# Two-layer graph network message passing with sorted edges and row normalisation

A Trainium2 kernel in raw Bass, and a series of changes to it. Each change is traced through the code, then its result is given.

`setup` loads the constants and edge rows, builds sort keys, transposes edge columns through PSUM and clears `g.acc` on Pool. `sort_rows` runs a compare-exchange network in which VectorE makes minima, maxima and swap masks while ScalarE writes the maxima back. `layer0` has Pool gather node features, VectorE build weighted one-hot tiles, TensorE multiply the two into two `pre` tensors in PSUM, and VectorE add each finished window into `g.acc`. `norm_stage` brings 512 columns of `g.acc` per batch through TensorE, normalises each node's row on VectorE and ScalarE, and has Pool clear the columns for the next layer. Each phase is its own block, and inside a block counting semaphores order the engines.

## The inputs

The reference program's inputs, by name, type and shape:

~~~text
x: float32 [8192, 128]
src: int32 [262144]
dst: int32 [262144]
edge_attr_9: float32 [262144, 9]
edge_weight: float32 [262144]
L0_gnn_W: float32 [128, 128]
L1_gnn_w0: float32 [32, 1, 32]
L1_gnn_w1: float32 [32, 1, 32]
L1_gnn_w2: float32 [32, 1, 32]
L1_gnn_w3: float32 [32, 1, 32]
L1_gnn_w4: float32 [32, 1, 32]
~~~

## The kernel

This version passes the check below. Parts that the changes do not touch are left out, as marked.

~~~python
from contextlib import ExitStack
import numpy as np
import concourse.bass as bass
from concourse import mybir
ALU = mybir.AluOpType
ACT = mybir.ActivationFunctionType
AX_X = mybir.AxisListType.X
F32 = mybir.dt.float32
BF16 = mybir.dt.bfloat16
I32 = mybir.dt.int32
P = 128
D = 128
MUL = 32
NA = 9
ROW_TILES = 16
HALF_TILES = 8
QUAD_TILES = 4
ROW_EDGES = ROW_TILES * P
TABLES = 0
EPS = 1e-5
NEIGHBORS = 10.0
WIN0 = 704
SRC_BITS = 13
KEY_BIT = 30
WIN = 16
QUAD_WIN = 56
GROUP_WIN = 192
TILE_BITS = 6
QUAD_BITS = 8
C_IDENT = 0
C_COEF = C_IDENT + P
C_IOTA = C_COEF + 4 * NA
C_ALL = C_IOTA + WIN0
# ... lines 34 to 63 left out
def gnn_kernel(nc, x, src, dst, attr, weight, w_lin, w_tp, consts, out, tables, x1):
# ... lines 65 to 72 left out
    with ExitStack() as ctx:
        def sb(name, shape, dt):
            return ctx.enter_context(nc.sbuf_tensor(name, shape, dt))
# ... lines 76 to 91 left out
        with ExitStack() as mid:
            def sm(name, shape, dt):
                return mid.enter_context(nc.sbuf_tensor(name, shape, dt))
            g.keys = sm("keys", [P, ROW_EDGES], F32)
            g.w_row = sm("w_row", [P, ROW_EDGES], F32)
            g.gather_id = sm("gather_id", [P, ROW_EDGES + 2 * ROW_TILES], I32)
            g.src_rel = sm("src_rel", [P, ROW_EDGES], F32)
            g.base_f = sm("base_f", [P, g.RN], F32)
            g.base = sm("base", [P, g.RN], I32)
# ... lines 101 to 106 left out
def link_farthest(nc, link, a, b, far, reach, miss, limit):
    link(nc.vector.scalar_tensor_tensor(out=far, in0=a, scalar=-limit / 2.0, in1=b, op0=ALU.add, op1=ALU.subtract))
    link(nc.vector.tensor_reduce(reach, far.rearrange("p a b -> p (a b)"), AX_X, ALU.max, apply_absolute_value=True))
    link(nc.vector.tensor_scalar(miss, reach, limit / 2.0, None, ALU.is_gt))
def set_passes(nc, g, layer, win, passes, on):
    nc.vector.tensor_scalar(g.keep[:, layer:layer + 1], on, -1.0, 1.0, ALU.mult, ALU.add)
    nc.vector.tensor_scalar(g.jump[:, layer:layer + 1], on, float(win), None, ALU.mult)
    nc.vector.tensor_scalar(g.n_pass[:, layer:layer + 1], on, float(passes - 1), 1.0, ALU.mult, ALU.add)
def setup(nc, g, src, dst, weight, w_lin, consts):
    RN, TN = g.RN, g.TN
    with ExitStack() as ctx:
        def sb(name, shape, dt):
            return ctx.enter_context(nc.sbuf_tensor(name, shape, dt))
        def sem(name):
            return ctx.enter_context(nc.semaphore(name))
# ... lines 122 to 131 left out
        some = sb("some", [P, 4], F32)
        some1 = sb("some1", [P, 1], F32)
        pt = ctx.enter_context(nc.psum_tensor("pt", [P, 4, 512], F32))
        pa = ctx.enter_context(nc.psum_tensor("pa", [P, 2, 512], F32))
        consts_in = sem("consts_in")
        rows_in = [sem(f"rows_in{i}") for i in range(3)]
        rows_made = sem("rows_made")
        key_step = sem("key_step")
        ident_made = sem("ident_made")
        split_made = sem("split_made")
        group_done = sem("group_done")
        group_out = sem("group_out")
        miss_made = sem("miss_made")
        miss_sum = sem("miss_sum")
        dve_step = sem("dve_step")
        wt_done = sem("wt_done")
        col_groups = [(which, q) for q in range(4) for which in range(2)]
        n_groups = len(col_groups) + 4
        block = ctx.enter_context(nc.Block())
        @block.sync
        def _(sp):
            sp.dma_start(g.cst[:], consts).then_inc(consts_in, 16)
            sp.dma_start(w_in[:], w_lin).then_inc(consts_in, 16)
            sp.dma_start(rows_i[0][0:RN, :], src.rearrange("(r c) -> r c", r=RN)).then_inc(rows_in[0], 16)
            sp.dma_start(rows_i[1][0:RN, :], dst.rearrange("(r c) -> r c", r=RN)).then_inc(rows_in[1], 16)
            sp.dma_start(g.w_row[:], weight.rearrange("(r c) -> r c", r=RN)).then_inc(rows_in[2], 16)
        @block.gpsimd
        def _(pool):
            nc.gpsimd.memset(g.acc[:], 0.0)
        @block.vector
        def _(dve):
            steps = [0]
            def link(ins):
                steps[0] += 1
                ins.then_inc(dve_step, 1)
                dve.wait_ge(dve_step, steps[0])
            dve.wait_ge(consts_in, 32)
            nc.vector.tensor_copy(g.ident_bf[:, 0:RN], g.cst[:, C_IDENT:C_IDENT + RN])
            nc.vector.tensor_copy(g.ident_bf[:, RN:RN + 1], g.cst[:, C_IDENT:C_IDENT + 1]).then_inc(ident_made, 1)
            for i in range(2):
                dve.wait_ge(rows_in[i], 16)
                nc.vector.tensor_copy(rows_f[i][:], rows_i[i][:]).then_inc(rows_made, 1)
            dve.wait_ge(rows_made, 2)
            key_bits = g.keys[:].bitcast(I32)
            nc.vector.tensor_scalar(key_bits, rows_i[0][:], SRC_BITS, 2 ** KEY_BIT, ALU.logical_shift_left,
                                    ALU.bitwise_or).then_inc(key_step, 1)
            dve.wait_ge(key_step, 1)
            nc.vector.tensor_tensor(key_bits, key_bits, rows_i[1][:], ALU.bitwise_or).then_inc(key_step, 1)
            dve.wait_ge(key_step, 2)
            link(nc.vector.tensor_scalar(rows_i[1][:], rows_i[1][:], P - 1, None, ALU.bitwise_and))
            link(nc.vector.tensor_copy(dst_lo[:], rows_i[1][:]))
            nc.vector.tensor_tensor(dst_hi[:], rows_f[1][:], rows_i[1][:], ALU.subtract).then_inc(split_made, 1)
            nc.vector.memset(ones[:], 1.0)
            link(nc.vector.memset(miss[:], 0.0))
            first = rows_f[1][0:RN, :].rearrange("r (a b e) -> r a b e", b=QUAD_TILES, e=P)[:, :, :, 0]
            n_quads = ROW_TILES // QUAD_TILES
            tests = [(first, first[:, :, 0:1], QUAD_TILES, QUAD_WIN - WIN),
                     (first[:, :, 0:1], first[:, 0:1, 0:1], 1, GROUP_WIN - QUAD_WIN)]
            for k, (a, b, n, limit) in enumerate(tests):
                link_farthest(nc, link, a, b.to_broadcast([RN, n_quads, n]),
                              far[0:RN, 0:n_quads * n].rearrange("p (a b) -> p a b", b=n), reach[0:RN, :],
                              miss[0:RN, 2 + k:3 + k], float(limit))
            dve.wait_ge(group_out, n_groups)
            nc.vector.tensor_copy(g.src_col[:, TN:TN + ROW_TILES], g.src_col[:, 0:ROW_TILES])
            by8 = [t.rearrange("p (a b) -> p a b", b=HALF_TILES) for t in (g.dst_col[:], g.tile_start[:], far[:])]
            link_farthest(nc, link, *by8, reach[:], miss[:, 1:2], WIN - 1.0)
            dve.sem_inc(miss_made, 1)
            dve.wait_ge(rows_in[2], 16)
            dve.wait_ge(miss_sum, 1)
            link(nc.vector.tensor_scalar(some[:], pa[:, 0, 0:4], 0.5, None, ALU.is_gt))
            link(nc.vector.tensor_reduce(some1[:], some[:, 1:4], AX_X, ALU.max))
            set_passes(nc, g, 1, WIN, g.PASSES1, some1[:])
        @block.tensor
        def _(pe):
            ident = g.cst[:, C_IDENT:C_IDENT + P]
            ident_rows = g.cst[0:RN, C_IDENT:C_IDENT + RN]
            pe.wait_ge(consts_in, 32)
            n = 0
            for which, q in col_groups:
                pe.wait_ge(rows_made, which + 1)
                if n >= 4:
                    pe.wait_ge(group_out, n - 3)
                for j in range(4):
                    k = 4 * q + j
                    last = nc.tensor.transpose(pt[:, n % 4, j * P:j * P + RN],
                                               rows_f[which][0:RN, k * P:(k + 1) * P], ident_rows)
                last.then_inc(group_done, 1)
                n += 1
            pe.wait_ge(ident_made, 1)
            pe.wait_ge(split_made, 1)
            for q in range(4):
                pe.wait_ge(group_out, n - 3)
                for j in range(4):
                    k = 4 * q + j
                    for part in range(2):
                        first = dst_parts[part][0:RN, k * P:k * P + 1].to_broadcast([RN, P])
                        last = nc.tensor.matmul(pt[:, n % 4, j * P:j * P + RN], first, g.ident_bf[0:RN, 0:RN],
                                                start=(part == 0), stop=(part == 1))
                last.then_inc(group_done, 1)
                n += 1
            nc.tensor.transpose(pa[:, 1, 0:P], w_in[:], ident).then_inc(wt_done, 1)
            pe.wait_ge(miss_made, 1)
            nc.tensor.matmul(pa[:, 0, 0:4], ones[:], miss[:], start=True, stop=True).then_inc(miss_sum, 1)
        @block.scalar
        def _(act):
            cols = [g.src_col, g.dst_col]
            for n in range(n_groups):
                if n < len(col_groups):
                    which, q = col_groups[n]
                    dest = cols[which]
                else:
                    q, dest = n - len(col_groups), g.tile_start
                act.wait_ge(group_done, n + 1)
                o = dest[:, 0:TN].rearrange("p (r k) -> p k r", k=ROW_TILES)[:, 4 * q:4 * q + 4, :]
                i = pt[:, n % 4, :].rearrange("p (j r) -> p j r", j=4)[:, :, 0:RN]
                nc.scalar.copy(o, i).then_inc(group_out, 1)
            act.wait_ge(wt_done, 1)
            nc.scalar.copy(g.w_t[:], pa[:, 1, 0:P])
def comparators(n):
    return [(p, k) for p in (1 << i for i in range(n.bit_length() - 1))
            for k in (p >> j for j in range(p.bit_length()))]
# ... lines 253 to 258 left out
def sort_rows(nc, g):
    n = ROW_EDGES
    stages = comparators(n)
    with ExitStack() as ctx:
        def sb(name, shape, dt):
            return ctx.enter_context(nc.sbuf_tensor(name, shape, dt))
        def sem(name):
            return ctx.enter_context(nc.semaphore(name))
# ... lines 267 to 272 left out
        first = sb("first", [P, 1], F32)
        last = sb("last", [P, 1], F32)
        wide = sb("wide", [P, 1], F32)
        miss = sb("sort_miss", [P, 1], F32)
# ... lines 277 to 279 left out
        turned = ctx.enter_context(nc.psum_tensor("turned", [P, 2, 512], F32))
        shown = ctx.enter_context(nc.psum_tensor("shown", [P, 2, 512], F32))
        w_saved = sem("w_saved")
        compared = sem("compared")
        high_made = sem("high_made")
        low_made = sem("low_made")
        high_moved = sem("high_moved")
        w_moved = sem("w_moved")
        step = sem("sort_step")
        edges_made = sem("edges_made")
        edges_turned = sem("edges_turned")
        diag_made = sem("diag_made")
        base_shown = sem("base_shown")
        block = ctx.enter_context(nc.Block(no_gpsimd_drain=True))
        def like(buf, p, k):
            if k == p:
                return buf[:].rearrange("r (b e) -> r b e", e=p)
            m = (n // (2 * p)) * (p - k)
            return buf[:, 0:m].rearrange("r (b g e) -> r b g e", b=n // (2 * p), e=k)
        @block.scalar
        def _(act):
            for s, (p, k) in enumerate(stages):
                key_hi = low_and_high(g.keys[:], n, p, k)[1]
                w_lo = low_and_high(g.w_row[:], n, p, k)[0]
                if s:
                    act.wait_ge(w_moved, 2 * s)
                nc.scalar.copy(like(w_low, p, k), w_lo).then_inc(w_saved, 1)
                act.wait_ge(low_made, s + 1)
                nc.scalar.copy(key_hi, like(higher, p, k)).then_inc(high_moved, 1)
        @block.vector
        def _(dve):
            for s, (p, k) in enumerate(stages):
                key_lo, key_hi = low_and_high(g.keys[:], n, p, k)
                w_lo, w_hi = low_and_high(g.w_row[:], n, p, k)
                if s:
                    dve.wait_ge(high_moved, s)
                    dve.wait_ge(low_made, s)
                    dve.wait_ge(w_moved, 2 * s)
                nc.vector.tensor_tensor(like(higher, p, k), key_lo, key_hi, ALU.max).then_inc(high_made, 1)
                nc.vector.tensor_tensor(like(swap, p, k), key_lo, key_hi, ALU.is_gt).then_inc(compared, 1)
                dve.wait_ge(compared, s + 1)
                dve.wait_ge(high_made, s + 1)
                nc.vector.tensor_tensor(key_lo, key_lo, key_hi, ALU.min).then_inc(low_made, 1)
                dve.wait_ge(w_saved, s + 1)
                nc.vector.copy_predicated(w_lo, like(swap, p, k), w_hi).then_inc(w_moved, 1)
                dve.wait_ge(w_moved, 2 * s + 1)
                nc.vector.copy_predicated(w_hi, like(swap, p, k), like(w_low, p, k)).then_inc(w_moved, 1)
            steps = [0]
            def link(ins):
                steps[0] += 1
                ins.then_inc(step, 1)
                dve.wait_ge(step, steps[0])
            last_stage = len(stages)
            dve.wait_ge(high_moved, last_stage)
            dve.wait_ge(low_made, last_stage)
            key_bits = g.keys[:].bitcast(I32)
            nc.vector.memset(ones[:], 1.0)
# ... lines 337 to 345 left out
            link(nc.vector.tensor_reduce(first[:], turned[:, 0, 0:P], AX_X, ALU.min))
            link(nc.vector.tensor_reduce(last[:], turned[:, 1, 0:P], AX_X, ALU.max))
            link(nc.vector.tensor_tensor(wide[:], last[:], first[:], ALU.subtract))
            link(nc.vector.tensor_scalar(miss[:], wide[:], WIN0 - 0.5, None, ALU.is_gt))
            link(nc.vector.tensor_scalar(diag[:], g.cst[:, C_IDENT:C_IDENT + g.RN], first[:], None, ALU.mult))
            dve.sem_inc(diag_made, 1)
            dve.wait_ge(base_shown, 1)
            link(nc.vector.tensor_scalar(some[:], shown[:, 1, 0:1], 0.5, None, ALU.is_gt))
            set_passes(nc, g, 0, WIN0, g.PASSES0, some[:])
            link(nc.vector.tensor_scalar(some[:], some[:], -1.0, 1.0, ALU.mult, ALU.add))
            link(nc.vector.tensor_scalar(g.base_f[:], shown[:, 0, 0:g.RN], some[:], None, ALU.mult))
            nc.vector.tensor_copy(g.base[:], g.base_f[:])
            nc.vector.tensor_tensor(g.src_rel[:].rearrange("p (c t) -> p c t", t=ROW_TILES), by_row,
                                    g.base_f[:].unsqueeze(2).to_broadcast([P, g.RN, ROW_TILES]), ALU.subtract)
        @block.tensor
        def _(pe):
            ident = g.cst[:, C_IDENT:C_IDENT + P]
            pe.wait_ge(edges_made, 1)
            for i in range(2):
                last = nc.tensor.transpose(turned[:, i, 0:P], edge[:, i, :], ident)
            last.then_inc(edges_turned, 1)
            pe.wait_ge(diag_made, 1)
            nc.tensor.matmul(shown[:, 0, 0:g.RN], ones[:], diag[:], start=True, stop=True)
            nc.tensor.matmul(shown[:, 1, 0:1], ones[:], miss[:], start=True, stop=True).then_inc(base_shown, 1)
def layer0(nc, g, x, w_tp):
    RN = g.RN
    H, Q, R = HALF_TILES, QUAD_TILES, ROW_TILES
    HOTS = 2 * Q
    with ExitStack() as ctx:
        def sb(name, shape, dt):
            return ctx.enter_context(nc.sbuf_tensor(name, shape, dt))
        def sem(name):
            return ctx.enter_context(nc.semaphore(name))
        ids = [[sb(f"l0_ids{z}_{h}", [P, H], I32) for h in range(2)] for z in range(2)]
        feat = [sb(f"l0_feat{z}", [P, R, D], F32) for z in range(2)]
        onehot = [sb(f"onehot{i}", [P, WIN0], F32) for i in range(HOTS)]
        w_scalar = sb("w_scalar", [P, MUL], F32)
        w_vec = [sb(f"w_vec{i}", [P, MUL], F32) for i in range(2)]
        off_f = sb("off_f", [P, g.TN], F32)
        word_f = sb("word_f", [P, g.TN // QUAD_TILES], F32)
        pre = [ctx.enter_context(nc.psum_tensor(f"l0_pre{z}", [P, 1024], F32)) for z in range(2)]
        ids_made = sem("l0_ids_made")
        feat_in = [[sem(f"l0_feat_in{z}_{q}") for q in range(R // Q)] for z in range(2)]
        hot_made = sem("l0_hot_made")
        quad_done = sem("quad_done")
        chunk_added = sem("chunk_added")
        pool_turn = sem("l0_pool_turn")
        gathers_ended = sem("gathers_ended")
        moved = sem("l0_moved")
        weights_in = sem("weights_in")
        l1_step = sem("l1_step")
        block = ctx.enter_context(nc.Block())
        def passes(eng):
            return eng.Fori(0, eng.value_load(g.n_pass[0:1, 0:1], min_val=1, max_val=g.PASSES0))
        @block.sync
        def _(sp):
            w0, w1, w2, w3, w4 = [w.rearrange("u v w -> (u v) w") for w in w_tp]
            loads = [(w_scalar, w0, w3), (w_vec[0], w1, w2), (w_vec[1], w1, w4)]
            for to, from_scalars, from_vectors in loads:
                sp.dma_start(to[0:MUL, :], from_scalars).then_inc(weights_in, 16)
                for i in range(3):
                    sp.dma_start(to[MUL + i:P:3, :], from_vectors).then_inc(weights_in, 16)
        @block.gpsimd
        def _(pool):
            pool.sem_inc(quad_done, 2 * (R // Q))
            with passes(pool) as w:
                with pool.Fori(0, RN // 2) as i:
                    for z in range(2):
                        u = w * RN + i * 2 + z
                        for q in range(R // Q):
                            if q % 2 == 0:
                                pool.wait_ge(ids_made, u * 2 + (q // 2 + 1))
                            pool.wait_ge(quad_done, u * (R // Q) + (q + 1))
                            pool.sem_inc(pool_turn, 1)
                            for t in range(Q * q, Q * q + Q):
                                pool.indirect_dma_start(
                                    feat[z][:, t, :], None, x,
                                    bass.IndirectOffsetOnAxis(ap=ids[z][t // H][:, t % H:t % H + 1], axis=0),
                                ).then_inc(feat_in[z][q], 16)
            passes_run = pool.value_load(g.n_pass[0:1, 0:1], min_val=1, max_val=g.PASSES0)
            for z in range(2):
                for q in range(R // Q):
                    pool.wait_ge(feat_in[z][q], passes_run * (8 * Q * RN))
            pool.sem_inc(gathers_ended, 1)
        @block.scalar
        def _(act):
            for z in range(2):
                for h in range(2):
                    nc.scalar.copy(ids[z][h][:], g.gather_id[:, z * R + h * H:z * R + h * H + H]
                                   ).then_inc(ids_made, 1)
            with passes(act) as w:
                with act.Fori(0, RN // 2) as i:
                    for z in range(2):
                        n = w * (RN // 2) + i
                        for h in range(2):
                            for q in range(2 * h, 2 * h + 2):
                                act.wait_ge(feat_in[z][q], n * (16 * Q) + 16 * Q)
                            nc.scalar.copy(ids[z][h][:],
                                           g.gather_id[:, bass.ds(i * (2 * R) + (z * R + 2 * R + h * H), H)]
                                           ).then_inc(ids_made, 1)
        @block.tensor
        def _(pe):
            pe.sem_inc(chunk_added, 2)
            with passes(pe) as w:
                with pe.Fori(0, RN // 2) as i:
                    for z in range(2):
                        u = w * RN + i * 2 + z
                        n = w * (RN // 2) + i
                        pe.wait_ge(chunk_added, u + 1)
                        for q in range(R // Q):
                            pe.wait_ge(hot_made, u * (R // Q) + (q + 1))
                            pe.wait_ge(feat_in[z][q], n * (16 * Q) + 16 * Q)
                            for t in range(Q * q, Q * q + Q):
                                for a, b in ((0, 512), (512, WIN0)):
                                    last = nc.tensor.matmul(pre[z][:, a:b], feat[z][:, t, :],
                                                            onehot[t % HOTS][:, a:b], start=(t == 0),
                                                            stop=(t == R - 1))
                            last.then_inc(quad_done, 1)
        @block.vector
        def _(dve):
            def layer1_tables(dve):
                TN, Q, R = g.TN, QUAD_TILES, ROW_TILES
                steps = [0]
                def link(ins):
                    steps[0] += 1
                    ins.then_inc(l1_step, 1)
                    dve.wait_ge(l1_step, steps[0])
                coef = g.cst[:, C_COEF:C_COEF + 4 * NA].rearrange("p (m c) -> p m c", c=4)
                dve.wait_ge(weights_in, 16 * 12)
                nc.vector.tensor_tensor(g.mix[:, :, 0:MUL], w_scalar[:].unsqueeze(1).to_broadcast([P, NA, MUL]),
                                        coef[:, :, 0:1].to_broadcast([P, NA, MUL]), ALU.mult)
                vec = g.mix[:, :, MUL:D].rearrange("p m (w k) -> p m w k", k=3)
                for wv, m0, m1 in ((w_vec[0], 0, 4), (w_vec[1], 4, NA)):
                    s4 = [P, m1 - m0, MUL, 3]
                    nc.vector.tensor_tensor(vec[:, m0:m1], wv[:].unsqueeze(1).unsqueeze(3).to_broadcast(s4),
                                            coef[:, m0:m1, 1:4].unsqueeze(2).to_broadcast(s4), ALU.mult)
                keep = g.keep[:, 1:2]
                starts = g.tile_start[:]
                by4 = starts.rearrange("p (a b) -> p a b", b=Q)
                off4 = off_f[:].rearrange("p (a b) -> p a b", b=Q)
                quad_first = starts.rearrange("p (a b c) -> p a b c", b=R // Q, c=Q)[:, :, :, 0]
                offq = off_f[:, 0:TN // Q].rearrange("p (a b) -> p a b", b=R // Q)
                def pack(offs, words, bits, out):
                    shift = float(2 ** bits)
                    link(nc.vector.scalar_tensor_tensor(words, offs[:, :, 3], shift, offs[:, :, 2], ALU.mult, ALU.add))
                    link(nc.vector.scalar_tensor_tensor(words, words, shift, offs[:, :, 1], ALU.mult, ALU.add))
                    link(nc.vector.tensor_scalar(out, words, keep, None, ALU.mult))
                assert 2 ** TILE_BITS > QUAD_WIN - WIN and 2 ** QUAD_BITS > GROUP_WIN - QUAD_WIN
                assert 3 * QUAD_BITS <= 24
                link(nc.vector.tensor_tensor(off4[:, :, 1:Q], by4[:, :, 1:Q],
                                             by4[:, :, 0:1].to_broadcast([P, TN // Q, Q - 1]), ALU.subtract))
                pack(off4, word_f[:], TILE_BITS, g.tile_offs[:])
                link(nc.vector.tensor_tensor(offq, quad_first, quad_first[:, :, 0:1].to_broadcast([P, RN, R // Q]),
                                             ALU.subtract))
                pack(offq, word_f[:, 0:RN], QUAD_BITS, g.quad_offs[:])
                link(nc.vector.tensor_scalar(off_f[:], starts, keep, None, ALU.mult))
                nc.vector.tensor_tensor(g.dst_rel[:], g.dst_col[:], off_f[:], ALU.subtract)
                link(nc.vector.tensor_copy(g.row_f[:], off_f[:].rearrange("p (a b) -> p a b", b=R)[:, :, 0]))
                link(nc.vector.tensor_copy(g.row_start[:], g.row_f[:]))
            layer1_tables(dve)
            iota = g.cst[:, C_IOTA:C_IOTA + WIN0]
            def hots(u, r, q):
                dve.wait_ge(quad_done, u * (R // Q) + (R // Q + q + 3))
                for t in range(Q * q, Q * q + Q):
                    col = bass.ds(r * R + t, 1)
                    last = nc.vector.tensor_scalar(onehot[t % HOTS][:], iota, g.src_rel[:, col],
                                                   g.w_row[:, col], ALU.is_equal, ALU.mult)
                last.then_inc(hot_made, 1)
            def add_chunk(u, r, z):
                at = dve.value_load(g.base[0:1, bass.ds(r, 1)], min_val=0, max_val=g.N - 1)
                dve.wait_ge(quad_done, u * (R // Q) + 3 * (R // Q))
                dve.wait_ge(chunk_added, u + 2)
                to = g.acc[:, bass.ds(at, WIN0)]
                nc.vector.tensor_tensor(to, to, pre[z][:, 0:WIN0], ALU.add).then_inc(chunk_added, 1)
            with passes(dve) as w:
                def chunk(i, z, first):
                    r = i * 2 + z
                    u = w * RN + r
                    hots(u, r, 0)
                    hots(u, r, 1)
                    if not first:
                        add_chunk(u - 1, r - 1, 1 - z)
                    hots(u, r, 2)
                    hots(u, r, 3)
                chunk(0, 0, True)
                chunk(0, 1, False)
                with dve.Fori(1, RN // 2) as i:
                    chunk(i, 0, False)
                    chunk(i, 1, False)
                add_chunk(w * RN + RN - 1, RN - 1, 1)
                dve.wait_ge(hot_made, w * (RN * (R // Q)) + RN * (R // Q))
                jump = g.jump[:, 0:1]
                nc.vector.tensor_scalar(g.src_rel[:], g.src_rel[:], jump, None, ALU.subtract).then_inc(moved, 1)
                nc.vector.tensor_scalar(g.base_f[:], g.base_f[:], jump, None, ALU.add).then_inc(moved, 1)
                dve.wait_ge(moved, w * 3 + 2)
                nc.vector.tensor_copy(g.base[:], g.base_f[:]).then_inc(moved, 1)
                dve.wait_ge(moved, w * 3 + 3)
BATCH = 4
SLOTS = 4
def norm_stage(nc, g, name, x_in, x_out, weights):
    NB = g.N // (BATCH * P)
    assert NB % SLOTS == 0 and NB > SLOTS
    with ExitStack() as ctx:
        def sb(n, shape, dt):
            return ctx.enter_context(nc.sbuf_tensor(f"{name}_{n}", shape, dt))
        def sem(n):
            return ctx.enter_context(nc.semaphore(f"{name}_{n}"))
        x_t = [sb(f"x{i}", [P, BATCH, D], F32) for i in range(SLOTS)]
        z = [sb(f"z{i}", [P, BATCH, D], F32) for i in range(SLOTS)]
        stats = [sb(f"stats{i}", [P, BATCH, 6], F32) for i in range(2)]
        mv = [sb(f"mv{i}", [P, BATCH, 2], F32) for i in range(2)]
        var = [sb(f"var{i}", [P, BATCH], F32) for i in range(2)]
        std = [sb(f"std{i}", [P, BATCH], F32) for i in range(2)]
        rstd = [sb(f"rstd{i}", [P, BATCH], F32) for i in range(2)]
        shift = [sb(f"shift{i}", [P, BATCH], F32) for i in range(2)]
        y = ctx.enter_context(nc.psum_tensor(f"{name}_y", [P, 2, 512], F32))
        loaded = [sem(f"loaded{i}") for i in range(SLOTS)]
        free = sem("free")
        y_made = sem("y_made")
        cleared = sem("cleared")
        stat_step = sem("stat_step")
        aggr_turn = sem("aggr_turn")
        var_made = sem("var_made")
        std_made = sem("std_made")
        rstd_made = sem("rstd_made")
        shift_made = sem("shift_made")
        normed = sem("normed")
        stored = [sem(f"stored{i}") for i in range(SLOTS)]
        block = ctx.enter_context(nc.Block())
        def tiles(ap):
            return ap.rearrange("(b p a) d -> b p a d", p=P, a=BATCH)
        @block.sync
        def _(sp):
            sp.sem_inc(free, SLOTS)
            with sp.Fori(0, NB // SLOTS) as i:
                for s in range(SLOTS):
                    b = i * SLOTS + s
                    sp.wait_ge(free, b + 1)
                    sp.dma_start(x_t[s][:], tiles(x_in)[bass.ds(b, 1)].squeeze(0)).then_inc(loaded[s], 16)
        @block.gpsimd
        def _(pool):
            if weights is not None:
                for b in range(NB):
                    pool.wait_ge(y_made, b + 1)
                    nc.gpsimd.memset(g.acc[:, b * (BATCH * P):(b + 1) * (BATCH * P)], 0.0).then_inc(cleared, 1)
        @block.tensor
        def _(pe):
            ident = g.cst[:, C_IDENT:C_IDENT + P]
            for b in range(NB):
                pe.wait_ge(free, b + (SLOTS - 1))
                nodes = g.acc[:, b * (BATCH * P):(b + 1) * (BATCH * P)].rearrange("f (p a) -> f a p", a=BATCH)
                for a in range(BATCH):
                    to = y[:, b % 2, a * P:(a + 1) * P]
                    if weights is not None:
                        last = nc.tensor.matmul(to, nodes[:, a, :], weights, start=True, stop=True)
                    else:
                        last = nc.tensor.transpose(to, nodes[:, a, :], ident)
                last.then_inc(y_made, 1)
        @block.scalar
        def _(act):
            def root(b, s):
                act.wait_ge(var_made, b + 1)
                nc.scalar.activation(std[s % 2][:], var[s % 2][:], ACT.Sqrt).then_inc(std_made, 1)
            def norm(b, s):
                act.wait_ge(shift_made, b + 1)
                for a in range(BATCH):
                    last = nc.scalar.activation(z[s][:, a, :], z[s][:, a, :], ACT.Identity,
                                                bias=shift[s % 2][:, a:a + 1], scale=rstd[s % 2][:, a:a + 1])
                last.then_inc(normed, 1)
            def store(b, s):
                act.wait_ge(normed, b + 1)
                act.dma_start(tiles(x_out)[bass.ds(b, 1)].squeeze(0), z[s][:]).then_inc(stored[s], 16)
            for s in range(SLOTS):
                if s >= 1:
                    root(s - 1, s - 1)
                if s >= 2:
                    norm(s - 2, s - 2)
                    store(s - 2, s - 2)
            with act.Fori(1, NB // SLOTS) as i:
                for s in range(SLOTS):
                    root(i * SLOTS + (s - 1), (s - 1) % SLOTS)
                    norm(i * SLOTS + (s - 2), (s - 2) % SLOTS)
                    store(i * SLOTS + (s - 2), (s - 2) % SLOTS)
            root(NB - 1, SLOTS - 1)
            for s in (SLOTS - 2, SLOTS - 1):
                norm(NB - SLOTS + s, s)
                store(NB - SLOTS + s, s)
            for s in range(SLOTS):
                act.wait_ge(stored[s], 16 * (NB // SLOTS))
        @block.vector
        def _(dve):
            def measure(i, s, first):
                b = i * SLOTS + s
                dve.wait_ge(y_made, b + 1)
                dve.wait_ge(loaded[s], i * 16 + 16)
                if not first:
                    dve.wait_ge(stored[s], i * 16)
                nc.vector.tensor_tensor(z[s][:], x_t[s][:], y[:, s % 2, :].rearrange("p (a d) -> p a d", a=BATCH),
                                        ALU.add).then_inc(free, 1)
                dve.wait_ge(free, b + (SLOTS + 1))
                for a in range(BATCH):
                    nc.vector.bn_stats(stats[s % 2][:, a, :], z[s][:, a, :]).then_inc(stat_step, 1)
                dve.wait_ge(stat_step, b * 8 + 4)
                if not first or s >= 2:
                    dve.wait_ge(shift_made, b - 1)
                dve.sem_inc(aggr_turn, 1)
                for a in range(BATCH):
                    nc.vector.bn_aggr(mv[s % 2][:, a, :], stats[s % 2][:, a, :]).then_inc(stat_step, 1)
                dve.wait_ge(stat_step, b * 8 + 8)
                nc.vector.tensor_scalar(var[s % 2][:], mv[s % 2][:, :, 1], EPS, None, ALU.add).then_inc(var_made, 1)
            def scale(b, s, first):
                dve.wait_ge(std_made, b + 1)
                if not first:
                    dve.wait_ge(normed, b - 1)
                nc.vector.reciprocal(rstd[s % 2][:], std[s % 2][:]).then_inc(rstd_made, 1)
                dve.wait_ge(rstd_made, b + 1)
                nc.vector.scalar_tensor_tensor(shift[s % 2][:], mv[s % 2][:, :, 0], -1.0, rstd[s % 2][:],
                                               ALU.mult, ALU.mult).then_inc(shift_made, 1)
            for s in range(SLOTS):
                measure(0, s, True)
                if s >= 1:
                    scale(s - 1, s - 1, s < 3)
            with dve.Fori(1, NB // SLOTS) as i:
                for s in range(SLOTS):
                    measure(i, s, False)
                    scale(i * SLOTS + (s - 1), (s - 1) % SLOTS, False)
            scale(NB - 1, SLOTS - 1, False)
def offset_in(word, k, bits, most):
    if k == 0:
        return 0
    low = (word >> (bits * (k - 1))) if k > 1 else word
    return (low & (2 ** bits - 1)).with_bounds(min_val=0, max_val=most)
def layer1(nc, g, x1, attr):
    RN, TN = g.RN, g.TN
    H, Q, R = HALF_TILES, QUAD_TILES, ROW_TILES
    with ExitStack() as ctx:
        def sb(name, shape, dt):
            return ctx.enter_context(nc.sbuf_tensor(name, shape, dt))
        def sem(name):
            return ctx.enter_context(nc.semaphore(name))
# ... lines 686 to 692 left out
        quad = ctx.enter_context(nc.psum_tensor("quad", [P, Q, 512], F32))
        attr_t = ctx.enter_context(nc.psum_tensor("attr_t", [P, 2, 512], F32))
        mixed = ctx.enter_context(nc.psum_tensor("mixed", [P, 2, 512], F32))
# ... lines 696 to 713 left out
        def passes(eng):
            return eng.Fori(0, eng.value_load(g.n_pass[0:1, 1:2], min_val=1, max_val=g.PASSES1))
        @block.sync
        def _(sp):
            attr_rows = attr.rearrange("(r t e) m -> r t (e m)", t=R, e=P)
            def load_attr(v, row, z):
                sp.wait_ge(attr_turned, v + 1)
                sp.dma_start(attr_in[z][:], attr_rows[bass.ds(row, 1)].squeeze(0)).then_inc(attr_here[z], 16)
            sp.sem_inc(attr_turned, 2)
            load_attr(0, 0, 0)
            with passes(sp) as w:
                with sp.Fori(0, RN // 2 - 1) as i:
                    load_attr(w * RN + i * 2 + 1, i * 2 + 1, 1)
                    load_attr(w * RN + i * 2 + 2, i * 2 + 2, 0)
                load_attr(w * RN + RN - 1, RN - 1, 1)
                load_attr(w * RN + RN, 0, 0)
            n_loads = sp.value_load(g.n_pass[0:1, 1:2], min_val=1, max_val=g.PASSES1)
            for z in range(2):
                sp.wait_ge(attr_here[z], n_loads * (8 * RN) + 16 * (1 - z))
            sp.sem_inc(loads_ended, 1)
        @block.gpsimd
        def _(pool):
            with passes(pool) as w:
                with pool.Fori(0, RN) as r:
                    u = w * RN + r
                    for q in range(R // Q):
                        if q % 2 == 0:
                            pool.wait_ge(ids_made, u * 2 + (q // 2 + 1))
                        pool.wait_ge(feat_used, u * R + 4 * q + 4)
                        pool.sem_inc(pool_turn, 1)
                        for t in range(Q * q, Q * q + Q):
                            pool.indirect_dma_start(
                                feat[:, t, :], None, x1,
                                bass.IndirectOffsetOnAxis(ap=ids[t // H][:, t % H:t % H + 1], axis=0),
                            ).then_inc(feat_in[t], 16)
            passes_run = pool.value_load(g.n_pass[0:1, 1:2], min_val=1, max_val=g.PASSES1)
            for t in range(R):
                pool.wait_ge(feat_in[t], passes_run * (16 * RN))
            pool.sem_inc(pool_turn, 1)
        @block.scalar
        def _(act):
            act.sem_inc(group_used, 2)
            for h in range(2):
                nc.scalar.copy(ids[h][:], g.src_col[:, h * H:h * H + H]).then_inc(ids_made, 1)
            with passes(act) as w:
                with act.Fori(0, RN // 2) as i:
                    for z in range(2):
                        r = i * 2 + z
                        u = w * RN + r
                        act.wait_ge(group_used, u + 1)
                        nc.scalar.memzero(group[z][:]).then_inc(group_zero, 1)
                        for h in range(2):
                            for t in range(h * H, h * H + H):
                                act.wait_ge(feat_in[t], u * 16 + 16)
                            nc.scalar.copy(ids[h][:], g.src_col[:, bass.ds(r * R + (R + h * H), H)]
                                           ).then_inc(ids_made, 1)
        @block.tensor
        def _(pe):
# ... lines 772 to 774 left out
            def turn_attr(v, v_half, z):
# ... lines 776 to 779 left out
                for m in range(NA):
                    last = nc.tensor.transpose(attr_t[:, z, m * R:(m + 1) * R], edges[:, :, m],
                                               g.cst[0:R, C_IDENT:C_IDENT + R])
                last.then_inc(attr_turned, 1)
            turn_attr(0, 0, 0)
            pe.wait_ge(zero_made, 1)
            with passes(pe) as w:
                with pe.Fori(0, RN // 2) as i:
                    for z in range(2):
# ... lines 789 to 809 left out
                        for m in range(NA):
                            last = nc.tensor.matmul(mixed[:, z, 0:GROUP_WIN], g.mix[:, m, :], group[z][:, m, :],
                                                    start=(m == 0), stop=(m == NA - 1))
                        last.then_inc(group_used, 1)
        @block.vector
        def _(dve):
            nc.vector.memset(zero_bf[:], 0.0).then_inc(zero_made, 1)
            dve.sem_inc(hot_made, 3)
            def hots(u, r, h, z):
                cols = bass.ds(r * R + h * H, H)
                s3, s4 = [P, H, WIN], [P, H, NA, WIN]
                by_tile = attr_t[:, z, 0:NA * R].rearrange("p (m t) -> p t m", m=NA)
                dve.wait_ge(hot_made, u * 2 + (h + 3))
                nc.vector.tensor_tensor(hot[:], g.cst[:, C_IOTA:C_IOTA + WIN].unsqueeze(1).to_broadcast(s3),
                                        g.dst_rel[:, cols].unsqueeze(2).to_broadcast(s3),
                                        ALU.is_equal).then_inc(hot_step, 1)
                dve.wait_ge(hot_step, u * 2 + (h + 1))
                dve.wait_ge(attr_turned, u + 3)
                dve.wait_ge(feat_used, u * R + (h * H + H))
                nc.vector.tensor_tensor(attr_hot[h][:], hot[:].unsqueeze(2).to_broadcast(s4),
                                        by_tile[:, h * H:h * H + H, :].unsqueeze(3).to_broadcast(s4),
                                        ALU.mult).then_inc(hot_made, 1)
# ... lines 832 to 849 left out
            with passes(dve) as w:
                def row(i, z, first=False, last=False):
                    r = i * 2 + z
                    u = w * RN + r
# ... lines 854 to 878 left out
_INS = ["x", "src", "dst", "edge_attr_9", "edge_weight", "L0_gnn_W"] + [f"L1_gnn_w{k}" for k in range(5)]
def kernel(**inputs):
# ... lines 881 to 884 left out
    for name in _INS + ["constants"]:
        a = np.ascontiguousarray(inputs[name] if name in inputs else constants(inputs["x"].shape[0]))
        arrays[f"in_{name}"] = a
        args.append(nc.dram_tensor(f"in_{name}", a.shape, mybir.dt.from_np(a.dtype), kind="ExternalInput").ap())
    n = inputs["x"].shape[0]
    out = nc.dram_tensor("out_0", (n, D), F32, kind="ExternalOutput").ap()
    tables = [nc.dram_tensor(f"table{k}", (n + P, D), F32, kind="Internal").ap() for k in range(TABLES)]
    x1 = nc.dram_tensor("x1", (n, D), F32, kind="Internal").ap()
# ... lines 893 to 896 left out
~~~

## The check

Each version is built for the chip and then run in the instruction-level simulator with its race detector on. The run must end, and the outputs must be finite and agree with the reference within bounds. A version can fail by a data race (a PSUM bank conflict among them), a semaphore race, a deadlock, NaN or inf, wrong values, a read of memory that it has not written, or a refusal by the build. The simulator fills memory that was never written with NaN and refuses most reads of bytes that still belong to an earlier tile.

## Change 1, to the kernel above

~~~diff
--- before.py
+++ after.py
@@ -147,7 +147,7 @@
         wt_done = sem("wt_done")
         col_groups = [(which, q) for q in range(4) for which in range(2)]
         n_groups = len(col_groups) + 4
-        block = ctx.enter_context(nc.Block())
+        block = ctx.enter_context(nc.Block(no_gpsimd_drain=True))
         @block.sync
         def _(sp):
             sp.dma_start(g.cst[:], consts).then_inc(consts_in, 16)
~~~

The block in `setup` is now opened with `no_gpsimd_drain=True`, so Pool is no longer drained where that block ends. Two things are to be checked: whether Pool's memset of `g.acc` is complete before `add_chunk` in `layer0` first reads and writes `g.acc`, and whether some wait or drain outside `setup` orders that memset before the accesses of other engines.

`nc.gpsimd.memset(g.acc[:], 0.0)` carries no `then_inc`, so no semaphore value of its own stands for its completion. With `no_gpsimd_drain=True` the end of the block shows only that Pool has dispatched the memset. The first `add_chunk` has `u` = 0 and waits for `quad_done` at 12 and `chunk_added` at 2. Eight of the 12 come from `pool.sem_inc(quad_done, 2 * (R // Q))`, four from matmuls, and the 2 from `pe.sem_inc(chunk_added, 2)`. The Trainium skill's PSUM page says that a sequencer increment follows dispatch of earlier work, not its completion. Neither wait covers the memset.

Outside `setup`, the block of `sort_rows` is also opened with `no_gpsimd_drain=True`, and the block end of `layer0` comes after `add_chunk`. The matmuls wait on `feat_in`, raised by later Pool gathers, but that counts the gathers' landed data, and Pool neither waits for the memset nor drains before it issues them. The sort takes time and orders nothing. VectorE's read of `to` in `g.acc` therefore races with the memset.

Verdict: it fails with a data race.

Result: the version failed with a data race.

~~~text
RaceCondition: Single-core race (core 0)
READ(acc) without proper synchronization with prior op WRITE(acc) which is Pool instruction #5, but this READ is only synchronized with Pool instructions through #4.
Prior Instruction I-59 :  PL Memset out=[dt.float32@acc_set:[[8896, 128], [1, 8896]]] mode=Const constant=0 
Current Instruction I-1911 : DVE TensorTensor out=[dt.float32@acc_set:R[DVE_tmp_1914][[8896, 128], [1, 704]]] in=[dt.float32@acc_set:R[DVE_tmp_1914][[8896, 128], [1, 704]], dt.float32@l0_pre0_set:[[1024, 128], [1, 704]]] op=AluOpType.add  update:S[chunk_added]++1
~~~

## Change 2, to the kernel above

~~~diff
--- before.py
+++ after.py
@@ -383,7 +383,9 @@
         w_vec = [sb(f"w_vec{i}", [P, MUL], F32) for i in range(2)]
         off_f = sb("off_f", [P, g.TN], F32)
         word_f = sb("word_f", [P, g.TN // QUAD_TILES], F32)
+        iota = ctx.enter_context(nc.psum_tensor("iota", [P, 1024], F32))
         pre = [ctx.enter_context(nc.psum_tensor(f"l0_pre{z}", [P, 1024], F32)) for z in range(2)]
+        iota_made = sem("iota_made")
         ids_made = sem("l0_ids_made")
         feat_in = [[sem(f"l0_feat_in{z}_{q}") for q in range(R // Q)] for z in range(2)]
         hot_made = sem("l0_hot_made")
@@ -429,6 +431,7 @@
             pool.sem_inc(gathers_ended, 1)
         @block.scalar
         def _(act):
+            nc.scalar.copy(iota[:, 0:WIN0], g.cst[:, C_IOTA:C_IOTA + WIN0]).then_inc(iota_made, 1)
             for z in range(2):
                 for h in range(2):
                     nc.scalar.copy(ids[z][h][:], g.gather_id[:, z * R + h * H:z * R + h * H + H]
@@ -503,12 +506,12 @@
                 link(nc.vector.tensor_copy(g.row_f[:], off_f[:].rearrange("p (a b) -> p a b", b=R)[:, :, 0]))
                 link(nc.vector.tensor_copy(g.row_start[:], g.row_f[:]))
             layer1_tables(dve)
-            iota = g.cst[:, C_IOTA:C_IOTA + WIN0]
+            dve.wait_ge(iota_made, 1)
             def hots(u, r, q):
                 dve.wait_ge(quad_done, u * (R // Q) + (R // Q + q + 3))
                 for t in range(Q * q, Q * q + Q):
                     col = bass.ds(r * R + t, 1)
-                    last = nc.vector.tensor_scalar(onehot[t % HOTS][:], iota, g.src_rel[:, col],
+                    last = nc.vector.tensor_scalar(onehot[t % HOTS][:], iota[:, 0:WIN0], g.src_rel[:, col],
                                                    g.w_row[:, col], ALU.is_equal, ALU.mult)
                 last.then_inc(hot_made, 1)
             def add_chunk(u, r, z):
@@ -585,9 +588,9 @@
         @block.gpsimd
         def _(pool):
             if weights is not None:
-                for b in range(NB):
+                with pool.Fori(0, NB) as b:
                     pool.wait_ge(y_made, b + 1)
-                    nc.gpsimd.memset(g.acc[:, b * (BATCH * P):(b + 1) * (BATCH * P)], 0.0).then_inc(cleared, 1)
+                    nc.gpsimd.memset(g.acc[:, bass.ds(b * (BATCH * P), BATCH * P)], 0.0).then_inc(cleared, 1)
         @block.tensor
         def _(pe):
             ident = g.cst[:, C_IDENT:C_IDENT + P]
~~~

In `layer0`, ScalarE copies the iota row into PSUM for `hots` to read, and in `norm_stage` Pool clears `g.acc` in a `Fori` loop. Two things are to be checked: whether each memset at `b * (BATCH * P)` covers only columns that TensorE has finished reading at `y_made` `b + 1`, and whether `iota_made` orders the `iota` copy before every read in `hots`.

`BATCH * P` is 512. For batch `b` TensorE reads `g.acc[:, b * (BATCH * P):(b + 1) * (BATCH * P)]` in four matmuls, each taking 128 columns at a step of four, and the fourth raises `y_made`. The TensorE skill page states that matmuls complete in program order, so `y_made` at `b + 1` means that all four reads of batch `b` have ended. Pool's trip `b` waits for that value and clears 512 columns from `b * (BATCH * P)`, the same range. Batch `b + 1` starts 512 columns further on, so the memset touches nothing still to be read.

`iota` takes two PSUM banks and the two `pre` tensors four, six of eight, in separate banks. ScalarE's first instruction copies 704 fp32 values from `g.cst` and raises `iota_made` to 1 on completion, with no wait in front of it. VectorE passes `dve.wait_ge(iota_made, 1)` before its pass loop, so every `hots` follows the copy. Nothing writes `iota` again, and fp32 holds the indices exactly for `ALU.is_equal`.

Verdict: it passes the check.

Result: the version passed the check.

## Change 3, on top of change 2

This one passes the check and is taken as given; a later change starts from it.

~~~diff
--- before.py
+++ after.py
@@ -588,9 +588,9 @@
         @block.gpsimd
         def _(pool):
             if weights is not None:
-                with pool.Fori(0, NB) as b:
+                for b in range(NB):
                     pool.wait_ge(y_made, b + 1)
-                    nc.gpsimd.memset(g.acc[:, bass.ds(b * (BATCH * P), BATCH * P)], 0.0).then_inc(cleared, 1)
+                    nc.gpsimd.memset(g.acc[:, b * (BATCH * P):(b + 1) * (BATCH * P)], 0.0).then_inc(cleared, 1)
         @block.tensor
         def _(pe):
             ident = g.cst[:, C_IDENT:C_IDENT + P]
~~~

## Change 4, on top of change 3

~~~diff
--- before.py
+++ after.py
@@ -431,7 +431,6 @@
             pool.sem_inc(gathers_ended, 1)
         @block.scalar
         def _(act):
-            nc.scalar.copy(iota[:, 0:WIN0], g.cst[:, C_IOTA:C_IOTA + WIN0]).then_inc(iota_made, 1)
             for z in range(2):
                 for h in range(2):
                     nc.scalar.copy(ids[z][h][:], g.gather_id[:, z * R + h * H:z * R + h * H + H]
@@ -506,7 +505,7 @@
                 link(nc.vector.tensor_copy(g.row_f[:], off_f[:].rearrange("p (a b) -> p a b", b=R)[:, :, 0]))
                 link(nc.vector.tensor_copy(g.row_start[:], g.row_f[:]))
             layer1_tables(dve)
-            dve.wait_ge(iota_made, 1)
+            iota = g.cst[:, C_IOTA:C_IOTA + WIN0]
             def hots(u, r, q):
                 dve.wait_ge(quad_done, u * (R // Q) + (R // Q + q + 3))
                 for t in range(Q * q, Q * q + Q):
~~~

The ScalarE copy into PSUM `iota` and the VectorE wait on `iota_made` are removed, and `iota` is bound in the VectorE function to the row in `g.cst`. Two things are to be checked: whether `iota[:, 0:WIN0]` in `hots` resolves to that slice of `g.cst` rather than the unwritten PSUM tensor, and whether no remaining instruction waits on `iota_made`.

`hots` is defined inside the VectorE function, and that function now assigns `iota = g.cst[:, C_IOTA:C_IOTA + WIN0]` before `hots` is defined or called. Python resolves a free name in the nearest enclosing function that binds it, so `iota` in `hots` is this slice and not the PSUM tensor of `layer0`. The slice has `WIN0` = 704 columns, and `iota[:, 0:WIN0]` takes all of them, matching the 704 columns of each `onehot` tile. `g.cst` is loaded in `setup`, where VectorE passes `dve.wait_ge(consts_in, 32)`, which covers that load and the load of `w_in`, 16 each. The PSUM tensor keeps two banks, and no instruction reads or writes it.

`iota_made` had one increment, on the ScalarE copy, and one wait, on VectorE, in the version it starts from. Both lines go together, so the semaphore stays 0 and no engine asks for more. VectorE's first two `hots` need `quad_done` at 7 and 8, which Pool's opening increment of 8 supplies, so `hot_made` rises and TensorE proceeds.

Verdict: it passes the check.

Result: the version passed the check.

## Change 5, to the kernel above

~~~diff
--- before.py
+++ after.py
@@ -585,9 +585,9 @@
         @block.gpsimd
         def _(pool):
             if weights is not None:
-                for b in range(NB):
+                with pool.Fori(0, NB) as b:
                     pool.wait_ge(y_made, b + 1)
-                    nc.gpsimd.memset(g.acc[:, b * (BATCH * P):(b + 1) * (BATCH * P)], 0.0).then_inc(cleared, 1)
+                    nc.gpsimd.memset(g.acc[:, bass.ds(b * (BATCH * P), BATCH * P)], 0.0).then_inc(cleared, 1)
         @block.tensor
         def _(pe):
             ident = g.cst[:, C_IDENT:C_IDENT + P]
~~~

Pool's clearing of `g.acc` in `norm_stage` moves from an unrolled Python loop to a `Fori` loop with a register-held column offset. Two things are to be checked: whether each memset through `bass.ds(b * (BATCH * P), BATCH * P)` touches only columns whose TensorE reads are complete at `y_made` `b + 1`, and whether the loop's `NB` iterations clear the same columns as the unrolled form.

TensorE handles batch `b` by slicing `g.acc[:, b * (BATCH * P):(b + 1) * (BATCH * P)]`, 512 columns, and viewing them as four sets of 128. The matmul for the last set carries `y_made`. By the TensorE skill page matmuls end in program order, so `b + 1` on that semaphore stands for the end of every read in batches 0 to `b`. In trip `b` Pool evaluates `pool.wait_ge(y_made, b + 1)` with the loop register and then clears `bass.ds(b * (BATCH * P), BATCH * P)`, a start of 512`b` and a length of 512. That range ends where batch `b + 1` begins, so no column still to be read is touched.

`pool.Fori(0, NB)` gives `b` the values 0 to `NB` - 1, the values of `range(NB)`. The starts are 0, 512, 1024 and so on, each 512 long, so the trips cover columns 0 to 512`NB` - 1 once each, as the fixed slices did. `cleared` still rises once per batch, and the block's default drain closes Pool's work.

Verdict: it passes the check.

Result: the version passed the check.
